# A change to a kernel

A Trainium2 kernel in raw Bass. Each change is traced through the code before it is run; then its result is given, and at the end why.

## The inputs

From the reference program:

~~~python
kernel_name = 'mk_conv_seq_d4_conv_nchw16_r2_0ba20d'
~~~

The reference program's inputs, by name, type and shape:

~~~text
x: float32 [1, 16, 64, 64]
L0_conv_style: float32 [1, 16, 64, 64]
L1_conv_pn_g: float32 [1024]
L1_conv_pn_b: float32 [1024]
L1_conv_Wqk_p: float32 [1024, 2048]
L1_conv_Wv_p: float32 [1024, 1024]
L1_conv_conv_p_w: float32 [128, 1, 3, 3]
L1_conv_conv_p_b: float32 [128]
L1_conv_Wout_p: float32 [1024, 1024]
L1_conv_pln_g: float32 [1024]
L1_conv_pln_b: float32 [1024]
L1_conv_Wqk_w: float32 [1024, 2048]
L1_conv_wn_g: float32 [16384]
L1_conv_wn_b: float32 [16384]
L1_conv_Wv_w: float32 [16384, 1024]
L1_conv_conv_w_w: float32 [128, 1, 3, 3]
L1_conv_conv_w_b: float32 [128]
L1_conv_Wout_w: float32 [1024, 16384]
L2_conv_w1: float32 [16, 16, 3, 3]
L2_conv_b1: float32 [16]
L2_conv_w2: float32 [16, 16, 3, 3]
L2_conv_b2: float32 [16]
L3_conv_pn_g: float32 [1024]
L3_conv_pn_b: float32 [1024]
L3_conv_Wqk_p: float32 [1024, 2048]
L3_conv_Wv_p: float32 [1024, 1024]
L3_conv_conv_p_w: float32 [128, 1, 3, 3]
L3_conv_conv_p_b: float32 [128]
L3_conv_Wout_p: float32 [1024, 1024]
L3_conv_pln_g: float32 [1024]
L3_conv_pln_b: float32 [1024]
L3_conv_Wqk_w: float32 [1024, 2048]
L3_conv_wn_g: float32 [16384]
L3_conv_wn_b: float32 [16384]
L3_conv_Wv_w: float32 [16384, 1024]
L3_conv_conv_w_w: float32 [128, 1, 3, 3]
L3_conv_conv_w_b: float32 [128]
L3_conv_Wout_w: float32 [1024, 16384]
~~~

## The kernel

This version passes the check below. Parts that the changes do not touch are left out, as marked.

~~~python
from contextlib import ExitStack
import numpy as np
import concourse.bass as bass
from concourse import mybir
F32 = mybir.dt.float32
ALU = mybir.AluOpType
ACT = mybir.ActivationFunctionType
AX = mybir.AxisListType
P = 128
C, IMG = 16, 64
HEADS = 8
XM = P // C
NX8 = IMG // XM
WIN = 32
NWIN = (IMG // WIN) ** 2
TOK = (IMG // XM) ** 2
PD = XM * XM * C
KT = PD // P
WD = WIN * WIN * C
SLOT = 2048
QUARTER = 4
HALF = 8
TURN = 2 * HALF
BANK = 512
EPS = 1e-5
SCALE = float(P) ** -0.5
OFF = -1e30
N_QKP, N_VP, N_QKW, N_OUTP = PD * 2 * PD // (P * SLOT), PD * PD // (P * SLOT), PD * 2 * PD // (P * SLOT), PD * PD // (P * SLOT)
N_VW, N_OUTW = WD * PD // (P * SLOT), PD * WD // (P * SLOT)
S_QKP = 0
S_VP = S_QKP + N_QKP
S_QKW = S_VP + N_VP
S_OUTP = S_QKW + N_QKW
S_VW = S_OUTP + N_OUTP
S_OUTW = S_VW + N_VW
PER_LAYER = S_OUTW + N_OUTW
TURNS = N_VW // TURN
GROUP = PD // P
N_QUARTERS = S_VW // QUARTER
N_HALVES = (N_VW + N_OUTW) // HALF
assert TURNS * TURN == N_VW == N_OUTW and HALF == GROUP and N_QUARTERS == TURN // QUARTER + 2
LAST_CUTS = (0, 4, 6, 7, 8)
CONST = {}
_at = 0
for _name, _n in (("ident", P), ("ones", P), ("blur_y", P), ("blur_x", 2 * IMG), ("pool", 32), ("mask_p", TOK),
                  ("mask_w", 32), ("spread", P), ("repeat", P), ("band", 3 * XM), ("edge", 2)):
    CONST[_name] = (_at, _n)
    _at += _n
N_CONST = _at
V_WNG, V_WNB, V_PNG, V_PNB, V_PLG, V_PLB, V_CPB, V_CWB, V_CPW, V_CWW = 0, 128, 256, 264, 272, 280, 288, 289, 290, 299
N_VEC = 308
N_SMALL = N_VEC - V_PNG
N_L2 = 2 * 9 * C + 2
def constants():
    c = np.zeros((P, N_CONST), np.float32)
    def put(name, a):
        c[:a.shape[0], CONST[name][0]:CONST[name][0] + a.shape[1]] = a
    p = np.arange(P)
    put("ident", np.eye(P))
    put("ones", np.ones((P, P)))
    g = np.exp(-0.5 * ((np.arange(13) - 6.0) / 2.0) ** 2)
    g /= g.sum()
    blur = np.zeros((IMG, IMG))
    for y in range(IMG):
        for k in range(13):
            s = abs(y + k - 6)
            blur[y, 2 * (IMG - 1) - s if s >= IMG else s] += g[k]
    put("blur_y", np.kron(np.eye(2), blur.T))
    halves = blur.T.reshape(IMG, NX8, 2, 4).transpose(2, 0, 1, 3).reshape(2, IMG, 32)
    put("blur_x", np.concatenate([np.kron(np.eye(2), h) for h in halves], 1))
    put("pool", np.equal.outer(p // 64 * C + p % C, np.arange(32)) / 16.0)
    t = np.arange(TOK)
    win, place = t // 32 * 2 + t // 4 % 2, t // 8 % 4 * 4 + t % 4
    put("mask_p", np.where(np.equal.outer(np.tile(win, 2), win), 0.0, OFF))
    q = np.arange(32)
    put("mask_w", np.where(np.equal.outer(q // 4, q // 4), 0.0, OFF))
    put("spread", np.tile(np.equal.outer(q, place // 2 * 4 + win), (1, 2)))
    put("repeat", np.equal.outer(np.arange(C), p % C))
    put("band", np.concatenate([np.equal.outer(p // C + 1 - dx, np.arange(XM)) for dx in range(3)], 1))
    put("edge", np.stack([p // C == XM - 1, p // C == 0], 1))
    return c
def build(nc, images, const, window_gains, small, l2w, quarters, halves, out, windows_last):
    with ExitStack() as ctx:
        def sb(name, *shape):
            return ctx.enter_context(nc.sbuf_tensor(name, list(shape), F32))
        def sem(name):
            return ctx.enter_context(nc.semaphore(name))
        ring = sb("ring", P, TURN * SLOT)
        extra = sb("extra", P, QUARTER * SLOT)
        cst = sb("cst", P, N_CONST)
        vec = sb("vec", P, 2, N_VEC)
        image = sb("image", P, IMG + 2, NX8 + 2)
        hidden = sb("hidden", P, IMG + 2, NX8 + 2)
        area = [sb(f"area{i}", P, 512) for i in range(10)]
        l2 = sb("l2", C, N_L2)
# ... lines 96 to 101 left out
        py = sb("py", P, 16, NX8)
# ... lines 103 to 106 left out
        v_pad = sb("v_pad", P, 163, 5)
        conv_p = sb("conv_p", P, 160, 5)
        wv_pad = sb("wv_pad", P, 27, 3)
        conv_w = sb("conv_w", P, 24, 3)
        soft = sb("soft", P, 3, 4)
        wqk_t = sb("wqk_t", P, 2, 32)
# ... lines 113 to 119 left out
        wf_t = sb("wf_t", P, HEADS, 32)
        zeros = sb("zeros", P, P)
        warm = sb("warm", P, 2)
        bank = [ctx.enter_context(nc.psum_tensor(f"bank{i}", [P, BANK], F32)) for i in range(8)]
        def cc(name, rows=P):
            a, n = CONST[name]
            return cst[0:rows, a:a + n]
        ident, ones = cc("ident"), cc("ones")
        pixels = image[:, 1:IMG + 1, 1:NX8 + 1]
        residual = area[9][:, :].rearrange("p (s j w) -> p s j w", s=4, w=32)
        def a3(i, n):
            return area[i][:, :].rearrange("p (a b) -> p a b", b=n)
        images_landed, const_landed, l2_landed = (sem(n) for n in ("images_landed", "const_landed", "l2_landed"))
        gains_landed, small_landed = sem("gains_landed"), sem("small_landed")
        quarter_landed = [sem(f"quarter_landed{j}") for j in range(N_QUARTERS)]
        half_landed = [sem(f"half_landed{b}") for b in range(2)]
        slots_used = sem("slots_used")
        last_landed = [sem(f"last_landed{n}") for n in range(len(LAST_CUTS) - 1)]
        last_stored = sem("last_stored")
        pads_zeroed = sem("pads_zeroed")
        dve_step = sem("dve_step")
        (squared, blurred_y, blurred_y2, blur_copied, blur2_copied, field_ready, mean_sq, l0_var, l0_std, l0_done,
         vec_turned, vec_copied, l2_repeated, l2_rep_copied, taps_built, image_turned) = (sem(n) for n in (
             "squared", "blurred_y", "blurred_y2", "blur_copied", "blur2_copied", "field_ready", "mean_sq",
# ... lines 144 to 161 left out
        staged, group_copied, group_turned, group_added = (sem(n) for n in (
            "staged", "group_copied", "group_turned", "group_added"))
# ... lines 164 to 167 left out
        l0_part = front[:, C * IMG:2 * C * IMG].rearrange("p (s n) -> p s n", s=2)
        l0_blur = front[:, 2 * C * IMG:2 * C * IMG + 4 * BANK].rearrange("p (s n) -> p s n", s=2)
        out_rows = extra[0:IMG, 0:2 * BANK]
        def quarter_of(j):
            at = None if j in (0, N_QUARTERS - 1) else (j - 1) * QUARTER * SLOT
            return extra[:, :] if at is None else ring[:, at:at + QUARTER * SLOT]
        def slot_of(s):
            if s < S_VW:
                return quarter_of(s // QUARTER)[:, s % QUARTER * SLOT:(s % QUARTER + 1) * SLOT]
            at = (s - S_VW) % TURN * SLOT
            return ring[:, at:at + SLOT]
        def used(L, s):
            return L * PER_LAYER + s
        def added(L, g=0):
            return L * (2 + 2 * TURNS) + 2 + g
        LAST = WIN - 4
        block = ctx.enter_context(nc.Block())
        @block.sync
        def _(sp):
            sp.dma_start(l0_in[:, :, :], images).then_inc(images_landed, 16)
            sp.dma_start(cst[:, :], const).then_inc(const_landed, 16)
            def load_quarter(L, j):
                sp.dma_start(quarter_of(j), quarters[L * N_QUARTERS + j]).then_inc(quarter_landed[j], 16)
            def load_half(L, t, b, lo=0, hi=HALF):
                sp.dma_start(ring[:, (b * HALF + lo) * SLOT:(b * HALF + hi) * SLOT],
                             halves[t * 2 + (L * N_HALVES + b)][:, lo * SLOT:hi * SLOT]).then_inc(half_landed[b], 16)
            for L in range(2):
                load_quarter(L, 0)
                for j in range(1, N_QUARTERS - 1):
                    if L:
                        sp.wait_ge(slots_used, used(L, -HALF if j < 3 else 0))
                    elif j == N_QUARTERS - 2:
                        sp.wait_ge(image_turned, 1)
                    load_quarter(L, j)
                sp.wait_ge(slots_used, used(L, QUARTER))
                load_quarter(L, N_QUARTERS - 1)
                sp.wait_ge(slots_used, used(L, 2 * QUARTER))
                load_half(L, 0, 0, 0, QUARTER)
                sp.wait_ge(slots_used, used(L, 3 * QUARTER))
                load_half(L, 0, 0, QUARTER, HALF)
                sp.wait_ge(slots_used, used(L, 5 * QUARTER))
                load_half(L, 0, 1)
                with sp.Fori(1, 2 * TURNS - L) as t:
                    for b in range(2):
                        sp.wait_ge(slots_used, t * TURN + (used(L, S_VW) + b * HALF - HALF))
                        load_half(L, t, b)
            t = 2 * TURNS - 1
            sp.wait_ge(slots_used, used(1, S_VW) + t * TURN - HALF)
            load_half(1, t, 0)
            for n, landed in enumerate(last_landed):
                lo, hi = LAST_CUTS[n], LAST_CUTS[n + 1]
                sp.wait_ge(slots_used, used(1, S_VW) + t * TURN - HALF + hi)
                sp.dma_start(ring[:, (HALF + lo) * SLOT:(HALF + hi) * SLOT],
                             halves[2 * N_HALVES - 1][:, lo * SLOT:hi * SLOT]).then_inc(landed, 16)
            sp.wait_ge(last_copied, 1)
            sp.dma_start(windows_last, area[5][:, :]).then_inc(last_stored, 16)
            sp.wait_ge(last_stored, 16)
            sp.wait_ge(rows_stored, 16 * 2)
        @block.tensor
        def _(pe):
            mm = nc.tensor.matmul
            def turn(dst, src, rows=P):
                return mm(dst, src, ident[0:rows, 0:rows], start=True, stop=True)
            def quarter_there(L, s):
                if s % QUARTER == 0:
                    pe.wait_ge(quarter_landed[s // QUARTER], 16 * (L + 1))
            def half_there(L, t, b):
                fills = (N_HALVES // 2 + 1, N_HALVES // 2)[b]
                pe.wait_ge(half_landed[b], t * 16 + 16 * (L * fills + (2, 1)[b]))
            pe.wait_ge(const_landed, 16)
            pe.wait_ge(images_landed, 16)
            for pair in range(8):
                m = mm(bank[pair // 4][:, pair % 4 * P:pair % 4 * P + P], l0_in[:, 2 * pair:2 * pair + 2, :].rearrange("p c x -> p (c x)"),
# ... lines 241 to 254 left out
                        m = mm(bank[dst][xh * 64:xh * 64 + 64, pair * 64:pair * 64 + 64],
                               l0_blur[:, sq, pair * P + img * 64:pair * P + img * 64 + 64], blur_x[:, xh, :], start=True, stop=True)
                m.then_inc(field_ready, 1)
            for xh in range(2):
                m = mm(bank[4][xh * 64:xh * 64 + 64, :], ident[0:IMG, 0:IMG],
                       l0_in[0:IMG].rearrange("p c (a h b) -> p c a h b", h=2, b=4)[:, :, :, xh, :], start=True, stop=True)
            m.then_inc(field_ready, 1)
            pe.wait_ge(gains_landed, 16)
            for i in range(4):
                turn(bank[2][:, i * P:(i + 1) * P], area[0][:, i * P:(i + 1) * P])
            pe.wait_ge(small_landed, 16)
            turn(bank[3][:, 0:2 * N_SMALL], area[1][0:2 * N_SMALL, 0:P], rows=2 * N_SMALL).then_inc(vec_turned, 1)
            pe.wait_ge(l0_done, 1)
            for x8 in range(NX8):
# ... lines 269 to 273 left out
            for L in range(2):
# ... lines 275 to 291 left out
                if L == 0:
                    pe.wait_ge(l2_landed, 16)
                    mm(bank[7][:, 0:N_L2], cc("repeat", C), l2[:, :], start=True, stop=True).then_inc(l2_repeated, 1)
                fl = a3(0, TOK)
                pe.wait_ge(fl_ready, L + 1)
                for s in range(S_QKP, S_VP):
                    quarter_there(L, s)
                    w = slot_of(s).rearrange("p (m h b d) -> p m b h d", m=2, b=2, d=P)
                    for m2 in range(2):
                        for b in range(2):
                            m = mm(bank[4 + m2][b * 64:b * 64 + 64, :], fl[:, s - S_QKP, :], w[:, m2, b], start=(s == S_QKP), stop=(s == S_VP - 1))
                    m.then_inc(slots_used, 1)
                for s in range(S_VP, S_QKW):
                    quarter_there(L, s)
                    w = slot_of(s).rearrange("p (t h b d) -> p t b h d", t=2, b=2, d=P)
                    for t in range(2):
                        kt = 2 * (s - S_VP) + t
                        for b in range(2):
                            m = mm(bank[6][b * 64:b * 64 + 64, :], fl[:, kt, :], w[:, t, b], start=(kt == 0), stop=(kt == KT - 1))
                    m.then_inc(slots_used, 1)
                def qk_of_windows(lo, hi):
                    for s in range(lo, hi):
                        quarter_there(L, s)
                        w = slot_of(s)
                        for j in range(4):
                            m = mm(bank[7][32 * j:32 * j + 32, :], pooled_n[:, s - S_QKW, :], w[:, j * BANK:(j + 1) * BANK],
                                   start=(s == S_QKW), stop=(s == S_OUTP - 1))
                        m.then_inc(slots_used, 1)
                    return m
                for n, (src, copied) in enumerate(((4, q_copied), (5, k_copied), (6, v_copied))):
# ... lines 322 to 349 left out
                m.then_inc(attn_ready, 1)
                pe.wait_ge(wqkt_copied, L + 1)
                mm(bank[3][0:32, 256:288], wqk_t[:, 0, :], wqk_t[:, 1, :], start=True, stop=True).then_inc(wscores_ready, 1)
                pe.wait_ge(pf_ready, L + 1)
                for s in range(S_OUTP, S_VW):
                    quarter_there(L, s)
                    w = slot_of(s).rearrange("p (t f n) -> p t f n", t=2, f=2)
                    for t in range(2):
                        h = 2 * (s - S_OUTP) + t
                        for f in range(2):
                            m = mm(bank[4][f * 64:f * 64 + 64, :], a3(8, TOK)[:, h, :], w[:, t, f], start=(h == 0), stop=(h == HEADS - 1))
                    m.then_inc(slots_used, 1)
                pe.wait_ge(nds_ready, L + 1)
                turn(bank[3][0:32, 288:320], ww[:, 2, :], rows=32)
                mm(bank[3][:, 320:321], cc("spread", 32), wstat[:, 4:5], start=True, stop=True).then_inc(nds_turned, 1)
                pe.wait_ge(outp_scaled, L + 1)
                for s8 in range(4):
                    m = turn(bank[5][:, s8 * P:s8 * P + P], area[5][:, s8 * P:s8 * P + P])
                m.then_inc(outp_turned, 1)
                mm(bank[0][:, :], zeros[:, :], area[9][:, :], start=True, stop=False)
                with pe.Fori(0, TURNS) as i:
                    for k in range(TURN):
                        if k % HALF == 0:
                            pe.wait_ge(staged, i * 2 + (2 * TURNS * L + k // 8 + 1))
                            half_there(L, i, k // HALF)
                        w = slot_of(S_VW + k).rearrange("p (j n) -> p j n", j=4)
                        for j in range(4):
                            at = k % 8 * 8 + j // 2 * 4
                            m = mm(bank[0][32 * j:32 * j + 4, :], stage[:, k // 8, at:at + 4], w[:, j], start=False, stop=False)
                        m.then_inc(slots_used, 1)
                mm(bank[0][:, :], zeros[:, :], area[9][:, :], start=False, stop=True).then_inc(wv_ready, 1)
                pe.wait_ge(wv_copied, L + 1)
                for hl in range(4):
                    m = turn(bank[1][:, hl * P:hl * P + P], area[4][:, hl * P:hl * P + P])
                m.then_inc(wv_turned, 1)
                pe.wait_ge(wvt_ready, L + 1)
                turn(bank[2][0:32, 0:P], wv_t[:, :]).then_inc(wvr_turned, 1)
                pe.wait_ge(wvr_copied, L + 1)
                mm(bank[2][:, P:P + 32], wv_rows[:, :], nds_t[:, :], start=True, stop=True).then_inc(wattn_ready, 1)
                pe.wait_ge(wf_ready, L + 1)
                def group(i, g, onto=None):
                    for h in range(GROUP):
                        if onto is None and h == 0:
                            half_there(L, i + TURNS, g)
                        elif onto is not None and h in LAST_CUTS:
                            pe.wait_ge(last_landed[LAST_CUTS.index(h)], 16)
                        w = slot_of(S_OUTW + g * GROUP + h).rearrange("p (j n) -> p j n", j=4)
                        for j in range(4):
                            m = mm(bank[6 + g][32 * j:32 * j + 32, :], wf_t[:, h, :], w[:, j],
                                   start=(h == 0 and onto is None), stop=(h == GROUP - 1))
                        m.then_inc(slots_used, 1)
                    return m
                def turn_group(copied, g):
                    pe.wait_ge(group_copied, copied)
                    for s8 in range(4):
                        m = turn(bank[4 + g][:, s8 * P:s8 * P + P], area[4 + g][:, s8 * P:s8 * P + P])
                    m.then_inc(group_turned, 1)
# ... lines 407 to 411 left out
                    def conv(n, src, dst):
                        def rows(dy, dx8):
                            return src[:, dy:dy + IMG, 1 + dx8:1 + dx8 + NX8]
                        mm(dst[:, :], taps[:, n, 0, :], rows(0, 0), start=True, stop=False)
                        for dy in range(3):
                            mm(dst[0:32, :], taps_edge[:, n, dy, 0, :], rows(dy, -1), start=False, stop=False)
                            mm(dst[96:128, :], taps_edge[:, n, dy, 1, :], rows(dy, 1), start=False, stop=False)
                        mm(dst[:, :], taps[:, n, 1, :], rows(1, 0), start=False, stop=False)
                        return mm(dst[:, :], taps[:, n, 2, :], rows(2, 0), start=False, stop=True)
# ... lines 421 to 437 left out
        @block.scalar
        def _(act):
            sc = nc.scalar
            act.dma_start(area[0][:, :], window_gains).then_inc(gains_landed, 16)
            act.dma_start(area[1][0:2 * N_SMALL, 0:P], small).then_inc(small_landed, 16)
            act.dma_start(l2[:, :], l2w).then_inc(l2_landed, 16)
            act.wait_ge(pads_zeroed, 1)
            sc.activation(warm[:, 0:1], zeros[:, 0:1], ACT.Sqrt)
            act.wait_ge(blurred_y, 1)
# ... lines 447 to 499 left out
                def copy_group(i, g):
                    act.wait_ge(slots_used, i * TURN + used(L, S_OUTW + GROUP * (g + 1)))
                    act.wait_ge(group_added, i * 2 + added(L, g - 1))
                    sc.copy(area[4 + g][:, :], bank[6 + g][:, :]).then_inc(group_copied, 1)
# ... lines 504 to 517 left out
        @block.gpsimd
        def _(pool):
            g = nc.gpsimd
            for buf in (image, hidden, v_pad, wv_pad, pooled_n, wf_t, taps_edge, zeros, area[9], conv_p, conv_w):
                shape = buf[tuple(slice(None) for _ in buf.shape)]
                m = g.memset(shape, 0.0)
            m.then_inc(pads_zeroed, 1)
            for L in range(2):
                vv = vec[:, L, :]
                pool.wait_ge(vec_copied, 1)
                pool.wait_ge(centered, 2 * L + 1)
                if L:
                    pool.wait_ge(wv_ready, L)
                g.tensor_tensor(a3(8, TOK), a3(0, TOK), vv[:, V_PNG:V_PNG + 8].unsqueeze(2).to_broadcast([P, 8, TOK]), ALU.mult).then_inc(gained, 1)
                pool.wait_ge(centered, 2 * L + 2)
                g.tensor_tensor(a3(7, NWIN), a3(2, NWIN), vv[:, V_WNG:V_WNG + P].unsqueeze(2).to_broadcast([P, P, NWIN]), ALU.mult).then_inc(gained_w, 1)
        @block.vector
        def _(dve):
            v = nc.vector
            steps = [0]
            def then(ins):
                steps[0] += 1
                ins.then_inc(dve_step, 1)
                dve.wait_ge(dve_step, steps[0])
# ... lines 542 to 563 left out
            v.tensor_tensor(l0_blur[:, 1, 0:BANK].rearrange("p (x8 xl c) -> p c x8 xl", xl=4, c=C),
                            work.rearrange("p (c x8 xl) -> p c x8 xl", c=C, xl=4),
                            bank[6][:, :].rearrange("p (c x8 xl) -> p c x8 xl", c=C, xl=4), ALU.add).then_inc(l0_done, 1)
            dve.wait_ge(image_turned, 1)
            dve.wait_ge(pads_zeroed, 1)
            v.tensor_copy(pixels, bank[4][:, :].rearrange("p (x y) -> p y x", x=NX8)).then_inc(image_ready, 1)
            def build_taps():
                dve.wait_ge(l2_rep_copied, 1)
                band = cc("band").rearrange("p (d x) -> p d x", d=3)
                for n in range(2):
                    w = l2_rep[:, n * 9 * C:(n + 1) * 9 * C].rearrange("p (y x c) -> p y x c", y=3, x=3)
                    for dx in range(3):
                        dst = taps[:, n] if dx == 0 else tap_tmp
                        for dy in range(3):
                            m = v.tensor_tensor(dst[:, dy, :].rearrange("p (x c) -> p x c", c=C), w[:, dy, dx, :].unsqueeze(1).to_broadcast([P, XM, C]),
                                                band[:, dx, :].unsqueeze(2).to_broadcast([P, XM, C]), ALU.mult)
                        then(m)
                        if dx:
                            then(v.tensor_tensor(taps[:, n], taps[:, n], tap_tmp[:, :, :], ALU.add))
                    for side, (dx, at) in enumerate(((0, 0), (2, C))):
                        m = v.tensor_scalar(taps_edge[:, n, :, side, at:at + C], w[:, :, dx, :], cc("edge")[:, side:side + 1], None, ALU.mult)
                then(m)
                v.tensor_copy(tap_tmp[:, 0, 0:1], taps[:, 0, 0, 0:1]).then_inc(taps_built, 1)
            def softmax(L, x, part, subtracted, exp_done, shape):
                def wide(i):
                    return part[i].unsqueeze(len(shape) - 1).to_broadcast(shape) if len(shape) == 3 else part[i].to_broadcast(shape)
                then(v.tensor_reduce(part[0], x, AX.X, ALU.max))
                v.tensor_tensor(x, x, wide(0), ALU.subtract).then_inc(subtracted, 1)
                dve.wait_ge(exp_done, L + 1)
                then(v.tensor_reduce(part[1], x, AX.X, ALU.add))
                then(v.reciprocal(part[2], part[1]))
                return v.tensor_tensor(x, x, wide(2), ALU.mult)
            for L in range(2):
# ... lines 597 to 653 left out
                for wx in range(2):
                    m = v.tensor_copy(vp[:, :, wx, 0:4, 0:4], vt[:, :, wx])
                then(m)
                dve.wait_ge(scores_ready, L + 1)
                s4 = area[4][:, 0:256].rearrange("p (h m) -> p h m", m=TOK)
                then(v.scalar_tensor_tensor(s4, bank[3][:, 0:256].rearrange("p (h m) -> p h m", m=TOK), SCALE,
                                            cc("mask_p").unsqueeze(1).to_broadcast([P, 4, TOK]), ALU.mult, ALU.add))
                softmax(L, s4, [soft[:, n, :] for n in range(3)], sub_ready, exp_ready, [P, 4, TOK]).then_inc(probs_ready, 1)
                flat = v_pad[:, :, :].rearrange("p a b -> p (a b)")
                taps9 = [4, 0, 1, 2, 3, 5, 6, 7, 8]
                for n, tap in enumerate(taps9):
                    at = (2 + tap // 3 - 1) * 5 + tap % 3 - 1
                    src = flat[:, at:at + 159 * 5].rearrange("p (a b) -> p a b", b=5)[:, :, 0:4]
                    wt = vv[:, V_CPW + tap:V_CPW + tap + 1]
                    if n == 0:
                        then(v.tensor_scalar(conv_p[:, 0:159, 0:4], src, wt, vv[:, V_CPB:V_CPB + 1], ALU.mult, ALU.add))
                    else:
                        then(v.scalar_tensor_tensor(conv_p[:, 0:159, 0:4], src, wt, conv_p[:, 0:159, 0:4], ALU.mult, ALU.add))
                cp = conv_p[:, :, :].rearrange("p (a w y) x -> p a w y x", w=2, y=5)
                ct = area[8][:, :].rearrange("p (a y w x) -> p a w y x", y=4, w=2, x=4)
                dve.wait_ge(scores_ready, L + 1)
# ... lines 675 to 679 left out
                for b in range(2):
                    m = v.tensor_tensor(both[:, b], both[:, b], bank[5 + b][:, 0:256].rearrange("p (h t) -> p h t", t=TOK), ALU.add)
                m.then_inc(pf_ready, 1)
                dve.wait_ge(wqk_turned, L + 1)
                for n in range(2):
                    m = v.tensor_copy(wqk_t[:, n, :].rearrange("p (j h w) -> p j h w", j=2, w=4),
                                      bank[7][:, :].rearrange("p (h j w) -> p j h w", j=4, w=32)[:, 2 * n:2 * n + 2, :, 0:4])
                m.then_inc(wqkt_copied, 1)
                dve.wait_ge(wscores_ready, L + 1)
                then(v.scalar_tensor_tensor(ww[:, 0, :], bank[3][0:32, 256:288], SCALE, cc("mask_w", 32), ALU.mult, ALU.add))
                then(softmax(L, ww[:, 0, :], [wstat[:, n:n + 1] for n in range(3)], wsub_ready, wexp_ready, [32, 32]))
# ... lines 691 to 702 left out
                v.tensor_copy(nds_t[:, :], bank[3][0:32, 288:320]).then_inc(nds_copied, 1)
                dve.wait_ge(slots_used, used(L, S_VW))
                v.tensor_scalar(area[5][:, :], bank[4][:, :], diag_tok[:, 0:1], None, ALU.mult).then_inc(outp_scaled, 1)
                dve.wait_ge(outp_turned, L + 1)
                part = bank[5][:, :].rearrange("p (s f y w n) -> p f w y n s", s=4, f=2, y=8, w=2)
                rows = pixels.rearrange("p (y n f) (w s) -> p f w y n s", n=4, f=2, s=4)
                for f in range(2):
                    for wx in range(2):
                        m = v.tensor_tensor(rows[:, f, wx], part[:, f, wx], rows[:, f, wx], ALU.add)
                    m.then_inc(group_added, 1)
                dve.wait_ge(wv_turned, L + 1)
                halves = bank[1][:, :].rearrange("p (h j w) -> p j h w", j=4, w=32)
                wvt = wv_t[:, :].rearrange("p (j h w) -> p j h w", j=2, w=4)
# ... lines 716 to 730 left out
                dve.wait_ge(wattn_ready, L + 1)
                v.tensor_tensor(wf_t[:, :, 0:4].rearrange("p h (y x) -> p h y x", x=2), bank[2][:, P:P + 32].rearrange("p (h y x) -> p h y x", y=2, x=2),
                                conv_w[:, :, :].rearrange("p (h y) x -> p h y x", y=3)[:, :, 0:2, 0:2], ALU.add).then_inc(wf_ready, 1)
                def add_group(i, g):
                    dve.wait_ge(group_turned, i * 2 + (2 * TURNS * L + g + 1))
                    grp = bank[4 + g][:, :].rearrange("p (s j w) -> p w j s", s=4, w=32)
                    for wy in range(2):
                        y = 1 + wy * WIN + 4 * g
                        rows = bass.ds(i * 8 + y, 4) if not isinstance(i, int) else slice(i * 8 + y, i * 8 + y + 4)
                        dst = image[:, rows, 1:1 + NX8].rearrange("p j (x s) -> p x j s", s=4)
                        m = v.tensor_tensor(dst, grp[:, 2 * wy:2 * wy + 2], dst, ALU.add)
                    m.then_inc(group_added, 1)
# ... lines 743 to 760 left out
def in_tiles(w, tiles):
    return w.reshape(-1, tiles, P, w.shape[1]).transpose(0, 2, 1, 3).reshape(-1, P, tiles * w.shape[1])
def kernel(**inputs):
    import concourse.bacc as bacc
    from concourse.bass_utils import run_bass_kernel_spmd
    def arr(name):
        return np.ascontiguousarray(inputs[name])
    nc = bacc.Bacc("TRN2", target_bir_lowering=False, num_devices=1, dynamic_dma_scratch_size=256)
    arrays = {}
    def dram(name, a):
        arrays[name] = np.ascontiguousarray(a)
        return nc.dram_tensor(name, a.shape, mybir.dt.from_np(a.dtype), kind="ExternalInput").ap()
    gains, smalls, first, rest = [], [], [], []
    for n in ("L1_conv", "L3_conv"):
        v = {k: arr(f"{n}_{k}") for k in ("pn_g", "pn_b", "pln_g", "pln_b", "conv_p_b", "conv_w_b", "conv_p_w", "conv_w_w", "wn_g", "wn_b")}
        gains += [v[k].reshape(P, P) for k in ("wn_g", "wn_b")]
        smalls += [v[k].reshape(-1, P) for k in ("pn_g", "pn_b", "pln_g", "pln_b", "conv_p_b", "conv_w_b")]
        smalls += [v[k].reshape(P, 9).T for k in ("conv_p_w", "conv_w_w")]
        first += [in_tiles(arr(f"{n}_{k}"), QUARTER * SLOT // arr(f"{n}_{k}").shape[1]) for k in ("Wqk_p", "Wv_p", "Wqk_w", "Wout_p")]
        rest += [in_tiles(arr(f"{n}_Wv_w"), HALF * SLOT // PD)]
        out_w = arr(f"{n}_Wout_w")
        rest += [in_tiles(out_w[:, at:at + SLOT], HALF) for at in range(0, WD, SLOT)]
    quarters, halves = dram("quarters", np.concatenate(first)), dram("halves", np.concatenate(rest))
    l2w = np.concatenate([arr(f"L2_conv_{k}").transpose(1, 2, 3, 0).reshape(C, 9 * C) for k in ("w1", "w2")]
                         + [arr(f"L2_conv_{k}").reshape(C, 1) for k in ("b1", "b2")], 1)
    images = dram("images", np.concatenate([arr("x")[0], arr("L0_conv_style")[0]], 1).transpose(1, 0, 2))
    const, l2 = dram("const", constants()), dram("l2w", l2w)
    window_gains, small = dram("window_gains", np.concatenate(gains, 1)), dram("small", np.concatenate(smalls))
    out = nc.dram_tensor("out", (2, WIN - 4, IMG * C), F32, kind="ExternalOutput").ap()
    windows_last = nc.dram_tensor("windows_last", (P, WIN * C), F32, kind="ExternalOutput").ap()
    build(nc, images, const, window_gains, small, l2, quarters, halves, out, windows_last)
    r = run_bass_kernel_spmd(nc, [arrays], core_ids=[0]).results[0]
    last = r["windows_last"].reshape(4, 32, WIN * C)[:, 0:NWIN].reshape(4, 2, 2, WIN, C).transpose(1, 0, 2, 3, 4).reshape(2, 4, IMG, C)
    rows = np.concatenate([r["out"].reshape(2, WIN - 4, IMG, C), last], 1)
    return np.ascontiguousarray(rows.reshape(IMG, IMG, C).transpose(2, 0, 1))[None]
~~~

## The check

Each version is built for the chip and then run in the instruction-level simulator with its race detector on. The run must end, and the outputs must be finite and agree with the reference within bounds. A version can fail by a data race, a semaphore race, a deadlock, NaN or inf, wrong values, a read of memory that it has not written, or a refusal by the build. The simulator fills memory that was never written with NaN and refuses most reads of bytes that still belong to an earlier tile.

## Change 1, to the kernel above

~~~diff
--- before.py
+++ after.py
@@ -36,17 +36,18 @@
 PER_LAYER = S_OUTW + N_OUTW
 TURNS = N_VW // TURN
 GROUP = PD // P
-N_QUARTERS = S_VW // QUARTER
-N_HALVES = (N_VW + N_OUTW) // HALF
-assert TURNS * TURN == N_VW == N_OUTW and HALF == GROUP and N_QUARTERS == TURN // QUARTER + 2
+N_HALVES = (TURN + N_VW + N_OUTW) // HALF
+assert TURNS * TURN == N_VW == N_OUTW and HALF == GROUP and S_VW == TURN + 2 * QUARTER
 LAST_CUTS = (0, 4, 6, 7, 8)
 CONST = {}
 _at = 0
-for _name, _n in (("ident", P), ("ones", P), ("blur_y", P), ("blur_x", 2 * IMG), ("pool", 32), ("mask_p", TOK),
-                  ("mask_w", 32), ("spread", P), ("repeat", P), ("band", 3 * XM), ("edge", 2)):
+for _name, _n in (("blur_y", P), ("blur_x", 2 * IMG), ("pool", 32), ("mask_p", TOK), ("band", 3 * XM), ("edge", 2),
+                  ("mask_w", 32), ("spread", P), ("repeat", P)):
     CONST[_name] = (_at, _n)
     _at += _n
 N_CONST = _at
+C_WIDE, C_LOW = CONST["pool"][0], CONST["mask_w"][0]
+LOW = 32
 V_WNG, V_WNB, V_PNG, V_PNB, V_PLG, V_PLB, V_CPB, V_CWB, V_CPW, V_CWW = 0, 128, 256, 264, 272, 280, 288, 289, 290, 299
 N_VEC = 308
 N_SMALL = N_VEC - V_PNG
@@ -56,8 +57,6 @@
     def put(name, a):
         c[:a.shape[0], CONST[name][0]:CONST[name][0] + a.shape[1]] = a
     p = np.arange(P)
-    put("ident", np.eye(P))
-    put("ones", np.ones((P, P)))
     g = np.exp(-0.5 * ((np.arange(13) - 6.0) / 2.0) ** 2)
     g /= g.sum()
     blur = np.zeros((IMG, IMG))
@@ -79,7 +78,7 @@
     put("band", np.concatenate([np.equal.outer(p // C + 1 - dx, np.arange(XM)) for dx in range(3)], 1))
     put("edge", np.stack([p // C == XM - 1, p // C == 0], 1))
     return c
-def build(nc, images, const, window_gains, small, l2w, quarters, halves, out, windows_last):
+def build(nc, images, blurs, const, const_low, window_gains, small, l2w, ends, halves, out, windows_last):
     with ExitStack() as ctx:
         def sb(name, *shape):
             return ctx.enter_context(nc.sbuf_tensor(name, list(shape), F32))
@@ -120,23 +119,25 @@
         wf_t = sb("wf_t", P, HEADS, 32)
         zeros = sb("zeros", P, P)
         warm = sb("warm", P, 2)
+        ident = sb("ident", P, P)[:, :]
+        ones = sb("ones", P, P)[:, :]
         bank = [ctx.enter_context(nc.psum_tensor(f"bank{i}", [P, BANK], F32)) for i in range(8)]
         def cc(name, rows=P):
             a, n = CONST[name]
             return cst[0:rows, a:a + n]
-        ident, ones = cc("ident"), cc("ones")
         pixels = image[:, 1:IMG + 1, 1:NX8 + 1]
         residual = area[9][:, :].rearrange("p (s j w) -> p s j w", s=4, w=32)
         def a3(i, n):
             return area[i][:, :].rearrange("p (a b) -> p a b", b=n)
-        images_landed, const_landed, l2_landed = (sem(n) for n in ("images_landed", "const_landed", "l2_landed"))
+        images_landed, blurs_landed, const_landed, l2_landed = (sem(n) for n in ("images_landed", "blurs_landed", "const_landed", "l2_landed"))
         gains_landed, small_landed = sem("gains_landed"), sem("small_landed")
-        quarter_landed = [sem(f"quarter_landed{j}") for j in range(N_QUARTERS)]
+        extra_landed = sem("extra_landed")
         half_landed = [sem(f"half_landed{b}") for b in range(2)]
         slots_used = sem("slots_used")
         last_landed = [sem(f"last_landed{n}") for n in range(len(LAST_CUTS) - 1)]
         last_stored = sem("last_stored")
         pads_zeroed = sem("pads_zeroed")
+        ident_built = sem("ident_built")
         dve_step = sem("dve_step")
         (squared, blurred_y, blurred_y2, blur_copied, blur2_copied, field_ready, mean_sq, l0_var, l0_std, l0_done,
          vec_turned, vec_copied, l2_repeated, l2_rep_copied, taps_built, image_turned) = (sem(n) for n in (
@@ -168,13 +169,10 @@
         l0_part = front[:, C * IMG:2 * C * IMG].rearrange("p (s n) -> p s n", s=2)
         l0_blur = front[:, 2 * C * IMG:2 * C * IMG + 4 * BANK].rearrange("p (s n) -> p s n", s=2)
         out_rows = extra[0:IMG, 0:2 * BANK]
-        def quarter_of(j):
-            at = None if j in (0, N_QUARTERS - 1) else (j - 1) * QUARTER * SLOT
-            return extra[:, :] if at is None else ring[:, at:at + QUARTER * SLOT]
         def slot_of(s):
-            if s < S_VW:
-                return quarter_of(s // QUARTER)[:, s % QUARTER * SLOT:(s % QUARTER + 1) * SLOT]
-            at = (s - S_VW) % TURN * SLOT
+            if s < QUARTER or S_VW - QUARTER <= s < S_VW:
+                return extra[:, s % QUARTER * SLOT:(s % QUARTER + 1) * SLOT]
+            at = (s - (QUARTER if s < S_VW else S_VW)) % TURN * SLOT
             return ring[:, at:at + SLOT]
         def used(L, s):
             return L * PER_LAYER + s
@@ -185,22 +183,32 @@
         @block.sync
         def _(sp):
             sp.dma_start(l0_in[:, :, :], images).then_inc(images_landed, 16)
-            sp.dma_start(cst[:, :], const).then_inc(const_landed, 16)
-            def load_quarter(L, j):
-                sp.dma_start(quarter_of(j), quarters[L * N_QUARTERS + j]).then_inc(quarter_landed[j], 16)
+            sp.dma_start(cst[:, 0:C_WIDE], blurs).then_inc(blurs_landed, 16)
+            def load_end(L, n):
+                sp.dma_start(extra[:, :], ends[2 * L + n]).then_inc(extra_landed, 16)
+            def load_small():
+                sp.dma_start(area[0][:, :], window_gains).then_inc(gains_landed, 16)
+                sp.dma_start(area[1][0:2 * N_SMALL, 0:P], small).then_inc(small_landed, 16)
+                sp.dma_start(cst[:, C_WIDE:C_LOW], const).then_inc(const_landed, 16)
+                sp.dma_start(cst[0:LOW, C_LOW:], const_low).then_inc(const_landed, 16)
+                sp.dma_start(l2[:, :], l2w).then_inc(l2_landed, 16)
             def load_half(L, t, b, lo=0, hi=HALF):
                 sp.dma_start(ring[:, (b * HALF + lo) * SLOT:(b * HALF + hi) * SLOT],
-                             halves[t * 2 + (L * N_HALVES + b)][:, lo * SLOT:hi * SLOT]).then_inc(half_landed[b], 16)
+                             halves[t * 2 + (L * N_HALVES + 2 + b)][:, lo * SLOT:hi * SLOT]).then_inc(half_landed[b], 16)
             for L in range(2):
-                load_quarter(L, 0)
-                for j in range(1, N_QUARTERS - 1):
-                    if L:
-                        sp.wait_ge(slots_used, used(L, -HALF if j < 3 else 0))
-                    elif j == N_QUARTERS - 2:
-                        sp.wait_ge(image_turned, 1)
-                    load_quarter(L, j)
+                load_end(L, 0)
+                if L == 0:
+                    load_small()
+                if L:
+                    sp.wait_ge(slots_used, used(L, -HALF))
+                load_half(L, -1, 0)
+                if L:
+                    sp.wait_ge(slots_used, used(L, 0))
+                else:
+                    sp.wait_ge(image_turned, 1)
+                load_half(L, -1, 1)
                 sp.wait_ge(slots_used, used(L, QUARTER))
-                load_quarter(L, N_QUARTERS - 1)
+                load_end(L, 1)
                 sp.wait_ge(slots_used, used(L, 2 * QUARTER))
                 load_half(L, 0, 0, 0, QUARTER)
                 sp.wait_ge(slots_used, used(L, 3 * QUARTER))
@@ -228,13 +236,16 @@
             mm = nc.tensor.matmul
             def turn(dst, src, rows=P):
                 return mm(dst, src, ident[0:rows, 0:rows], start=True, stop=True)
-            def quarter_there(L, s):
-                if s % QUARTER == 0:
-                    pe.wait_ge(quarter_landed[s // QUARTER], 16 * (L + 1))
             def half_there(L, t, b):
                 fills = (N_HALVES // 2 + 1, N_HALVES // 2)[b]
-                pe.wait_ge(half_landed[b], t * 16 + 16 * (L * fills + (2, 1)[b]))
-            pe.wait_ge(const_landed, 16)
+                before = 1 if t is None else (3, 2)[b]
+                pe.wait_ge(half_landed[b], (0 if t is None else t) * 16 + 16 * (L * fills + before))
+            def first_there(L, s):
+                if s in (0, S_VW - QUARTER):
+                    pe.wait_ge(extra_landed, 16 * (2 * L + (2 if s else 1)))
+                elif s in (QUARTER, QUARTER + HALF):
+                    half_there(L, None, s // HALF)
+            pe.wait_ge(blurs_landed, 16)
             pe.wait_ge(images_landed, 16)
             for pair in range(8):
                 m = mm(bank[pair // 4][:, pair % 4 * P:pair % 4 * P + P], l0_in[:, 2 * pair:2 * pair + 2, :].rearrange("p c x -> p (c x)"),
@@ -255,10 +266,12 @@
                         m = mm(bank[dst][xh * 64:xh * 64 + 64, pair * 64:pair * 64 + 64],
                                l0_blur[:, sq, pair * P + img * 64:pair * P + img * 64 + 64], blur_x[:, xh, :], start=True, stop=True)
                 m.then_inc(field_ready, 1)
+            pe.wait_ge(ident_built, 2)
             for xh in range(2):
                 m = mm(bank[4][xh * 64:xh * 64 + 64, :], ident[0:IMG, 0:IMG],
                        l0_in[0:IMG].rearrange("p c (a h b) -> p c a h b", h=2, b=4)[:, :, :, xh, :], start=True, stop=True)
             m.then_inc(field_ready, 1)
+            pe.wait_ge(const_landed, 16 * 2)
             pe.wait_ge(gains_landed, 16)
             for i in range(4):
                 turn(bank[2][:, i * P:(i + 1) * P], area[0][:, i * P:(i + 1) * P])
@@ -295,14 +308,14 @@
                 fl = a3(0, TOK)
                 pe.wait_ge(fl_ready, L + 1)
                 for s in range(S_QKP, S_VP):
-                    quarter_there(L, s)
+                    first_there(L, s)
                     w = slot_of(s).rearrange("p (m h b d) -> p m b h d", m=2, b=2, d=P)
                     for m2 in range(2):
                         for b in range(2):
                             m = mm(bank[4 + m2][b * 64:b * 64 + 64, :], fl[:, s - S_QKP, :], w[:, m2, b], start=(s == S_QKP), stop=(s == S_VP - 1))
                     m.then_inc(slots_used, 1)
                 for s in range(S_VP, S_QKW):
-                    quarter_there(L, s)
+                    first_there(L, s)
                     w = slot_of(s).rearrange("p (t h b d) -> p t b h d", t=2, b=2, d=P)
                     for t in range(2):
                         kt = 2 * (s - S_VP) + t
@@ -311,7 +324,7 @@
                     m.then_inc(slots_used, 1)
                 def qk_of_windows(lo, hi):
                     for s in range(lo, hi):
-                        quarter_there(L, s)
+                        first_there(L, s)
                         w = slot_of(s)
                         for j in range(4):
                             m = mm(bank[7][32 * j:32 * j + 32, :], pooled_n[:, s - S_QKW, :], w[:, j * BANK:(j + 1) * BANK],
@@ -352,7 +365,7 @@
                 mm(bank[3][0:32, 256:288], wqk_t[:, 0, :], wqk_t[:, 1, :], start=True, stop=True).then_inc(wscores_ready, 1)
                 pe.wait_ge(pf_ready, L + 1)
                 for s in range(S_OUTP, S_VW):
-                    quarter_there(L, s)
+                    first_there(L, s)
                     w = slot_of(s).rearrange("p (t f n) -> p t f n", t=2, f=2)
                     for t in range(2):
                         h = 2 * (s - S_OUTP) + t
@@ -362,10 +375,6 @@
                 pe.wait_ge(nds_ready, L + 1)
                 turn(bank[3][0:32, 288:320], ww[:, 2, :], rows=32)
                 mm(bank[3][:, 320:321], cc("spread", 32), wstat[:, 4:5], start=True, stop=True).then_inc(nds_turned, 1)
-                pe.wait_ge(outp_scaled, L + 1)
-                for s8 in range(4):
-                    m = turn(bank[5][:, s8 * P:s8 * P + P], area[5][:, s8 * P:s8 * P + P])
-                m.then_inc(outp_turned, 1)
                 mm(bank[0][:, :], zeros[:, :], area[9][:, :], start=True, stop=False)
                 with pe.Fori(0, TURNS) as i:
                     for k in range(TURN):
@@ -378,6 +387,10 @@
                             m = mm(bank[0][32 * j:32 * j + 4, :], stage[:, k // 8, at:at + 4], w[:, j], start=False, stop=False)
                         m.then_inc(slots_used, 1)
                 mm(bank[0][:, :], zeros[:, :], area[9][:, :], start=False, stop=True).then_inc(wv_ready, 1)
+                pe.wait_ge(outp_scaled, L + 1)
+                for s8 in range(4):
+                    m = turn(bank[5][:, s8 * P:s8 * P + P], area[5][:, s8 * P:s8 * P + P])
+                m.then_inc(outp_turned, 1)
                 pe.wait_ge(wv_copied, L + 1)
                 for hl in range(4):
                     m = turn(bank[1][:, hl * P:hl * P + P], area[4][:, hl * P:hl * P + P])
@@ -438,9 +451,6 @@
         @block.scalar
         def _(act):
             sc = nc.scalar
-            act.dma_start(area[0][:, :], window_gains).then_inc(gains_landed, 16)
-            act.dma_start(area[1][0:2 * N_SMALL, 0:P], small).then_inc(small_landed, 16)
-            act.dma_start(l2[:, :], l2w).then_inc(l2_landed, 16)
             act.wait_ge(pads_zeroed, 1)
             sc.activation(warm[:, 0:1], zeros[:, 0:1], ACT.Sqrt)
             act.wait_ge(blurred_y, 1)
@@ -518,6 +528,9 @@
         @block.gpsimd
         def _(pool):
             g = nc.gpsimd
+            g.memset(ones, 1.0).then_inc(ident_built, 1)
+            pool.wait_ge(ident_built, 1)
+            g.affine_select(ident, ones, [[1, P]], ALU.is_equal, 0.0, base=0, channel_multiplier=-1).then_inc(ident_built, 1)
             for buf in (image, hidden, v_pad, wv_pad, pooled_n, wf_t, taps_edge, zeros, area[9], conv_p, conv_w):
                 shape = buf[tuple(slice(None) for _ in buf.shape)]
                 m = g.memset(shape, 0.0)
@@ -569,6 +582,7 @@
             v.tensor_copy(pixels, bank[4][:, :].rearrange("p (x y) -> p y x", x=NX8)).then_inc(image_ready, 1)
             def build_taps():
                 dve.wait_ge(l2_rep_copied, 1)
+                dve.wait_ge(const_landed, 16 * 2)
                 band = cc("band").rearrange("p (d x) -> p d x", d=3)
                 for n in range(2):
                     w = l2_rep[:, n * 9 * C:(n + 1) * 9 * C].rearrange("p (y x c) -> p y x c", y=3, x=3)
@@ -584,11 +598,13 @@
                         m = v.tensor_scalar(taps_edge[:, n, :, side, at:at + C], w[:, :, dx, :], cc("edge")[:, side:side + 1], None, ALU.mult)
                 then(m)
                 v.tensor_copy(tap_tmp[:, 0, 0:1], taps[:, 0, 0, 0:1]).then_inc(taps_built, 1)
-            def softmax(L, x, part, subtracted, exp_done, shape):
+            def softmax(L, x, part, subtracted, exp_done, shape, meanwhile=None):
                 def wide(i):
                     return part[i].unsqueeze(len(shape) - 1).to_broadcast(shape) if len(shape) == 3 else part[i].to_broadcast(shape)
                 then(v.tensor_reduce(part[0], x, AX.X, ALU.max))
                 v.tensor_tensor(x, x, wide(0), ALU.subtract).then_inc(subtracted, 1)
+                if meanwhile:
+                    meanwhile()
                 dve.wait_ge(exp_done, L + 1)
                 then(v.tensor_reduce(part[1], x, AX.X, ALU.add))
                 then(v.reciprocal(part[2], part[1]))
@@ -654,21 +670,30 @@
                 for wx in range(2):
                     m = v.tensor_copy(vp[:, :, wx, 0:4, 0:4], vt[:, :, wx])
                 then(m)
+                flat = v_pad[:, :, :].rearrange("p a b -> p (a b)")
+                taps9 = [4, 0, 1, 2, 3, 5, 6, 7, 8]
+                def conv_taps(lo, hi):
+                    for n in range(lo, hi):
+                        tap = taps9[n]
+                        at = (2 + tap // 3 - 1) * 5 + tap % 3 - 1
+                        src = flat[:, at:at + 159 * 5].rearrange("p (a b) -> p a b", b=5)[:, :, 0:4]
+                        wt = vv[:, V_CPW + tap:V_CPW + tap + 1]
+                        if n == 0:
+                            then(v.tensor_scalar(conv_p[:, 0:159, 0:4], src, wt, vv[:, V_CPB:V_CPB + 1], ALU.mult, ALU.add))
+                        else:
+                            then(v.scalar_tensor_tensor(conv_p[:, 0:159, 0:4], src, wt, conv_p[:, 0:159, 0:4], ALU.mult, ALU.add))
+                conv_taps(0, 3)
                 dve.wait_ge(scores_ready, L + 1)
                 s4 = area[4][:, 0:256].rearrange("p (h m) -> p h m", m=TOK)
                 then(v.scalar_tensor_tensor(s4, bank[3][:, 0:256].rearrange("p (h m) -> p h m", m=TOK), SCALE,
                                             cc("mask_p").unsqueeze(1).to_broadcast([P, 4, TOK]), ALU.mult, ALU.add))
-                softmax(L, s4, [soft[:, n, :] for n in range(3)], sub_ready, exp_ready, [P, 4, TOK]).then_inc(probs_ready, 1)
-                flat = v_pad[:, :, :].rearrange("p a b -> p (a b)")
-                taps9 = [4, 0, 1, 2, 3, 5, 6, 7, 8]
-                for n, tap in enumerate(taps9):
-                    at = (2 + tap // 3 - 1) * 5 + tap % 3 - 1
-                    src = flat[:, at:at + 159 * 5].rearrange("p (a b) -> p a b", b=5)[:, :, 0:4]
-                    wt = vv[:, V_CPW + tap:V_CPW + tap + 1]
-                    if n == 0:
-                        then(v.tensor_scalar(conv_p[:, 0:159, 0:4], src, wt, vv[:, V_CPB:V_CPB + 1], ALU.mult, ALU.add))
-                    else:
-                        then(v.scalar_tensor_tensor(conv_p[:, 0:159, 0:4], src, wt, conv_p[:, 0:159, 0:4], ALU.mult, ALU.add))
+                softmax(L, s4, [soft[:, n, :] for n in range(3)], sub_ready, exp_ready, [P, 4, TOK], lambda: conv_taps(3, 4)).then_inc(probs_ready, 1)
+                conv_taps(4, 9)
+                dve.wait_ge(wqk_turned, L + 1)
+                for n in range(2):
+                    m = v.tensor_copy(wqk_t[:, n, :].rearrange("p (j h w) -> p j h w", j=2, w=4),
+                                      bank[7][:, :].rearrange("p (h j w) -> p j h w", j=4, w=32)[:, 2 * n:2 * n + 2, :, 0:4])
+                m.then_inc(wqkt_copied, 1)
                 cp = conv_p[:, :, :].rearrange("p (a w y) x -> p a w y x", w=2, y=5)
                 ct = area[8][:, :].rearrange("p (a y w x) -> p a w y x", y=4, w=2, x=4)
                 dve.wait_ge(scores_ready, L + 1)
@@ -680,11 +705,6 @@
                 for b in range(2):
                     m = v.tensor_tensor(both[:, b], both[:, b], bank[5 + b][:, 0:256].rearrange("p (h t) -> p h t", t=TOK), ALU.add)
                 m.then_inc(pf_ready, 1)
-                dve.wait_ge(wqk_turned, L + 1)
-                for n in range(2):
-                    m = v.tensor_copy(wqk_t[:, n, :].rearrange("p (j h w) -> p j h w", j=2, w=4),
-                                      bank[7][:, :].rearrange("p (h j w) -> p j h w", j=4, w=32)[:, 2 * n:2 * n + 2, :, 0:4])
-                m.then_inc(wqkt_copied, 1)
                 dve.wait_ge(wscores_ready, L + 1)
                 then(v.scalar_tensor_tensor(ww[:, 0, :], bank[3][0:32, 256:288], SCALE, cc("mask_w", 32), ALU.mult, ALU.add))
                 then(softmax(L, ww[:, 0, :], [wstat[:, n:n + 1] for n in range(3)], wsub_ready, wexp_ready, [32, 32]))
@@ -703,13 +723,6 @@
                 v.tensor_copy(nds_t[:, :], bank[3][0:32, 288:320]).then_inc(nds_copied, 1)
                 dve.wait_ge(slots_used, used(L, S_VW))
                 v.tensor_scalar(area[5][:, :], bank[4][:, :], diag_tok[:, 0:1], None, ALU.mult).then_inc(outp_scaled, 1)
-                dve.wait_ge(outp_turned, L + 1)
-                part = bank[5][:, :].rearrange("p (s f y w n) -> p f w y n s", s=4, f=2, y=8, w=2)
-                rows = pixels.rearrange("p (y n f) (w s) -> p f w y n s", n=4, f=2, s=4)
-                for f in range(2):
-                    for wx in range(2):
-                        m = v.tensor_tensor(rows[:, f, wx], part[:, f, wx], rows[:, f, wx], ALU.add)
-                    m.then_inc(group_added, 1)
                 dve.wait_ge(wv_turned, L + 1)
                 halves = bank[1][:, :].rearrange("p (h j w) -> p j h w", j=4, w=32)
                 wvt = wv_t[:, :].rearrange("p (j h w) -> p j h w", j=2, w=4)
@@ -731,6 +744,13 @@
                 dve.wait_ge(wattn_ready, L + 1)
                 v.tensor_tensor(wf_t[:, :, 0:4].rearrange("p h (y x) -> p h y x", x=2), bank[2][:, P:P + 32].rearrange("p (h y x) -> p h y x", y=2, x=2),
                                 conv_w[:, :, :].rearrange("p (h y) x -> p h y x", y=3)[:, :, 0:2, 0:2], ALU.add).then_inc(wf_ready, 1)
+                dve.wait_ge(outp_turned, L + 1)
+                part = bank[5][:, :].rearrange("p (s f y w n) -> p f w y n s", s=4, f=2, y=8, w=2)
+                rows = pixels.rearrange("p (y n f) (w s) -> p f w y n s", n=4, f=2, s=4)
+                for f in range(2):
+                    for wx in range(2):
+                        m = v.tensor_tensor(rows[:, f, wx], part[:, f, wx], rows[:, f, wx], ALU.add)
+                    m.then_inc(group_added, 1)
                 def add_group(i, g):
                     dve.wait_ge(group_turned, i * 2 + (2 * TURNS * L + g + 1))
                     grp = bank[4 + g][:, :].rearrange("p (s j w) -> p w j s", s=4, w=32)
@@ -776,19 +796,23 @@
         gains += [v[k].reshape(P, P) for k in ("wn_g", "wn_b")]
         smalls += [v[k].reshape(-1, P) for k in ("pn_g", "pn_b", "pln_g", "pln_b", "conv_p_b", "conv_w_b")]
         smalls += [v[k].reshape(P, 9).T for k in ("conv_p_w", "conv_w_w")]
-        first += [in_tiles(arr(f"{n}_{k}"), QUARTER * SLOT // arr(f"{n}_{k}").shape[1]) for k in ("Wqk_p", "Wv_p", "Wqk_w", "Wout_p")]
+        slots = np.concatenate([in_tiles(arr(f"{n}_{k}"), SLOT // arr(f"{n}_{k}").shape[1]) for k in ("Wqk_p", "Wv_p", "Wqk_w", "Wout_p")])
+        first += [slots[a:a + QUARTER].transpose(1, 0, 2).reshape(1, P, -1) for a in (0, S_VW - QUARTER)]
+        rest += [slots[a:a + HALF].transpose(1, 0, 2).reshape(1, P, -1) for a in (QUARTER, QUARTER + HALF)]
         rest += [in_tiles(arr(f"{n}_Wv_w"), HALF * SLOT // PD)]
         out_w = arr(f"{n}_Wout_w")
         rest += [in_tiles(out_w[:, at:at + SLOT], HALF) for at in range(0, WD, SLOT)]
-    quarters, halves = dram("quarters", np.concatenate(first)), dram("halves", np.concatenate(rest))
+    ends, halves = dram("ends", np.concatenate(first)), dram("halves", np.concatenate(rest))
     l2w = np.concatenate([arr(f"L2_conv_{k}").transpose(1, 2, 3, 0).reshape(C, 9 * C) for k in ("w1", "w2")]
                          + [arr(f"L2_conv_{k}").reshape(C, 1) for k in ("b1", "b2")], 1)
     images = dram("images", np.concatenate([arr("x")[0], arr("L0_conv_style")[0]], 1).transpose(1, 0, 2))
-    const, l2 = dram("const", constants()), dram("l2w", l2w)
+    table = constants()
+    blurs, const, const_low = dram("blurs", table[:, :C_WIDE]), dram("const", table[:, C_WIDE:C_LOW]), dram("const_low", table[:LOW, C_LOW:])
+    l2 = dram("l2w", l2w)
     window_gains, small = dram("window_gains", np.concatenate(gains, 1)), dram("small", np.concatenate(smalls))
     out = nc.dram_tensor("out", (2, WIN - 4, IMG * C), F32, kind="ExternalOutput").ap()
     windows_last = nc.dram_tensor("windows_last", (P, WIN * C), F32, kind="ExternalOutput").ap()
-    build(nc, images, const, window_gains, small, l2, quarters, halves, out, windows_last)
+    build(nc, images, blurs, const, const_low, window_gains, small, l2, ends, halves, out, windows_last)
     r = run_bass_kernel_spmd(nc, [arrays], core_ids=[0]).results[0]
     last = r["windows_last"].reshape(4, 32, WIN * C)[:, 0:NWIN].reshape(4, 2, 2, WIN, C).transpose(1, 0, 2, 3, 4).reshape(2, 4, IMG, C)
     rows = np.concatenate([r["out"].reshape(2, WIN - 4, IMG, C), last], 1)
~~~

### Trace

1. Hunks in order.
- Constants: N_QUARTERS goes, N_HALVES grows, the table is reordered with C_WIDE and C_LOW.
- `ident` and `ones` become own tensors; semaphores `blurs_landed`, `extra_landed`, `ident_built` appear, `quarter_landed` goes.
- `slot_of` is rewritten; sync loads `ends` and whole halves, and takes over the ACT queue's small loads.
- PE: `first_there`, new waits, and the four turns into bank 5 move behind the Wv loop.
- Pool builds `ones` and `ident`.
- DVE: `build_taps` waits for `const_landed`; conv taps are split round the softmax; the `wqk_t` copies move up; the four adds into `pixels` move from before the `wv_turned` wait to after `wf_ready`.
- Host: packing of `ends`, `halves` and the three tables.

2. Sizes. PD = 1024, WD = 16384, so S_VP = 8, S_QKW = 12, S_OUTP = 20, S_VW = 24, N_VW = N_OUTW = 64, TURNS = 4, PER_LAYER = 152. N_HALVES = 144/8 = 18 and the assertion gives 24 = 16 + 8. `slot_of` sends 0..3 and 20..23 to extra, 4..19 to ring slots 0..15, and 24 to ring slot 0. These are the old places.

3. Do the DRAM indices match? Each layer of `rest` has 2 + 8 + 8 = 18 halves. `t = -1` gives L*18 + b, t = 0 gives L*18 + 2 + b, t = 7 in layer 0 gives 16 and 17, `load_half(1, 7, 0)` gives 34, and the last cuts read 35. The transposed `slots` give [1, 128, 16384], slot-major, as `slot_of` reads them. `ends` holds 0..3 and 20..23 per layer. This agrees.

4. Do the half counts match? Layer 0 fills of half 0: 1 + 2 + 7 = 10; of half 1: 1 + 1 + 7 = 9. `fills` is (10, 9). First waits are 16 for s = 4 and s = 12; t = 0 waits 48 and 32; layer 1 starts at 176 and 160. The two pieces of t = 0, b = 0 may be in flight together, but the wait takes their total. The piece at `used(L, 8)` follows PE's wait on the earlier fill. `extra_landed` waits 16, 32, 48, 64, with each next load behind consumed slots. The Trainium skill's warning on DMAs sharing a semaphore is met, since no wait takes a partial sum.

5. Are ring overwrites guarded? In layer 0, half 1 waits for `image_turned`; half 0 covers only places formerly loaded without that wait. In layer 1, half 0 waits for 144 and half 1 for 152 consumed slots; the previous readers are finished.

6. Constants. Blur columns are 0..255, wide ones 256..377, low ones from 378 on 32 rows. `mask_w`, `spread` and `repeat` have 32, 32 and 16 rows, and the printed reads use 32 or C rows. PE takes both `const_landed` increments before later uses, and DVE takes 32 in `build_taps`. The new tensors add 1024 bytes per partition and cst loses 1024.

7. Is `ident` built legally and in time? Pool fills `ones`, waits for 1, and selects with j - p == 0, filling 0.0 elsewhere. PE waits for `ident_built` 2 before the first printed use. Whether lines 241 to 254 use `ones` earlier is not shown. The small loads target the same bytes and keep their semaphores.

8. Conv taps: tap 0 follows `then(m)` on `v_pad`, every tap uses `then`, and order 0..8 is preserved. The `wqk_turned` wait moves ahead of `pf_ready`, but PE already had to take `wqkt_copied` before `pf_ready`, so no new cycle appears there in the printed lines.

9. Do the moved turns deadlock? DVE releases `outp_scaled` after 24 slots, then waits for `wv_turned`. PE finishes Wv, takes `outp_scaled`, turns to bank 5, then turns `area[4]`. DVE reaches the adds after `wf_ready`, and `outp_turned` was raised earlier. No cycle. Bank 5 is next written by a turn of group 1, whose copy waits for `group_added` 2, so both f passes precede it.

10. What orders the moved adds against `add_group(0, 0)`, which reads and writes the same `image`? With n = 4 and f = 2, the f = 1 pass writes odd pixel rows 1, 3, and so on. `rows = ... slice(i * 8 + y, i * 8 + y + 4)` with y = 1 and 33 covers pixel rows 0..3 and 32..35, so rows 1, 3, 33 and 35 overlap. Formerly `wf_ready`, raised by a DVE instruction after the adds, lay on the path PE group → ACT copy → PE turn → DVE, so that path covered them. Now `wf_ready` is raised before the adds.

11. Does another wait on that path cover them? `added(0, -1)` = 2 - 1 = 1, so `copy_group(0, 0)` goes on at `group_added` 1. The increment sits inside `for f`, so value 1 is the f = 0 pass only. ACT raises `group_copied` to 1, PE turns, `group_turned` becomes 1, and `add_group(0, 0)` starts at `group_turned >= 1`. Nothing printed requires value 2, the f = 1 pass. In layer 1, the threshold is 11, where layer 0 ended at 10: again f = 0 only.

12. Does one queue suffice? The Trainium skill states that the drain does not make a same-engine VectorE read-after-write safe without a semaphore. The kernel's own `then` puts a wait between dependent DVE instructions. Between the f = 1 adds and `add_group` no `then` is printed; lines 743 to 760 and the `copied` argument in 407 to 411 are left out, so a covering wait there cannot be excluded. `copy_group(0, 1)` does wait for 2, but it serves group 1.

13. Weighing. Slot, half and constant bookkeeping closes. The open place is the f = 1 update of `pixels` followed by `add_group(0, 0)` on overlapping rows, with a chain that proves only f = 0. The likely values would be right, since the chain is long, but an ordering detector should name an unordered SBUF access. The forecast is a data race, tempered by the left-out loop lines.

Verdict before the run: it fails with a data race (chance of passing: 35 in 100).

### Result

The version failed with a data race.

~~~text
RaceCondition: Single-core race (core 0)
READ(image) without proper synchronization with prior op WRITE(image) which is DVE instruction #129, but this READ is only synchronized with DVE instructions through #128.
Prior Instruction I-1612 : DVE TensorTensor out=[dt.float32@image_set+21:[[660, 128], [20, 32], [1, 4]]] in=[dt.float32@bank5_set+64:[[512, 128], [8, 8], [1, 4], [128, 4]], dt.float32@image_set+21:[[660, 128], [20, 32], [1, 4]]] op=AluOpType.add 
Current Instruction I-1624 : DVE TensorTensor out=[dt.float32@image_set:R[DVE_tmp_1635][[660, 128], [4, 2], [10, 4], [1, 4]]] in=[dt.float32@bank4_set:[[512, 128], [1, 2], [32, 4], [128, 4]], dt.float32@image_set:R[DVE_tmp_1635][[660, 128], [4, 2], [10, 4], [1, 4]]] op=AluOpType.add 
~~~

## Trying a fix

Steps 10 to 12 found this fault. The prior write, #129, at `image` offset 21 with step 20 is the f = 1 pass; #128 is the f = 0 instruction raising `group_added` to 1, all `add_group` inherits. DVE needs a completion wait after both passes.

~~~diff
--- before.py
+++ after.py
@@ -752,4 +752,5 @@
                         m = v.tensor_tensor(rows[:, f, wx], part[:, f, wx], rows[:, f, wx], ALU.add)
                     m.then_inc(group_added, 1)
+                dve.wait_ge(group_added, added(L))
                 def add_group(i, g):
                     dve.wait_ge(group_turned, i * 2 + (2 * TURNS * L + g + 1))
~~~

`added(L)` is 2 in layer 0 and 12 in layer 1, exactly what the two f passes bring the count to, so DVE waits only on its own issued work and cannot deadlock there. Every `add_group` follows that wait and is ordered after all four adds. No count or buffer changes. The remaining risk is a later fault in left-out lines or in layer 1, such as a reader that relied on the adds' old place. Chance of passing: 85 in 100.

The patched version passed the check.

The pass confirms that `add_group` now starts behind both f passes in the simulator; the patched version was not run on a chip. The wait cures the fault and keeps every moved line. It gives up only the freedom of DVE to go on before its own adds complete. A higher threshold for g = 0 in `copy_group` could also order `add_group(0, 0)` behind both f passes. "all `add_group` inherits" is too wide: g = 1 waits behind `group_added` 2.

## Why change 1 failed

A same-engine read-after-write on DVE with no explicit drain between needs a semaphore wait, by the Trainium skill and by the check. Before the change, `wf_ready` came after the adds and carried their completion through PE into every group. Harm on a chip is unclear: one intervening DVE op removed the stale read in the measurements behind that rule; the wx = 1 add follows the wx = 0 add, but no printed DVE op stands between the wx = 1 add of the f = 1 pass and `add_group`. The ACT and PE chain gives time, not order.

The trace in hindsight. Steps 10 and 11 decided it and hold: overlapping odd pixel rows, and a threshold of 1, in layer 1 of 11, that the f = 0 pass alone meets.

Step 12 rested on left-out lines and left a covering wait possible; the message shows that there was none. Step 7 left an unseen early use of `ones` open, and step 8 judged cycles by printed lines; the patched version keeps both parts and passes, so neither fails in the simulator. The recounted half indices 34 and 35, the waits 48, 32, 176 and 160, and the columns 256 and 378 hold.

To carry over. When DVE writes are moved past an increment that downstream waits relied on, recompute which write the remaining threshold proves complete, especially where the increment sits inside a loop of several passes.
